# A change to a kernel

A Trainium2 kernel in raw Bass for eight cores. Each change is traced through the code before it is run; then its result is given, and at the end why.

## The inputs

The reference program's inputs, by name, type and shape, before any split over the cores:

~~~text
L0_attn_x: float32 [16, 2048, 1024]
L0_attn_conv_w: float32 [1024, 7]
L0_attn_norm1_w: float32 [1024]
L0_attn_norm2_w: float32 [1024]
L0_attn_Wdecay: float32 [1024, 1024]
L0_attn_bdecay: float32 [1024]
L0_attn_Wgate: float32 [1024, 1024]
L0_attn_bgate: float32 [1024]
L0_attn_state_scale: float32 []
L0_attn_Wk: float32 [1024, 256]
L0_attn_M: float32 [256, 256]
L0_attn_Wmem: float32 [256, 1024]
L0_attn_mem_scale: float32 []
L0_attn_Wc: float32 [3072, 1024]
L0_attn_bc: float32 [1024]
L0_attn_Wup: float32 [1024, 4096]
L0_attn_Wg: float32 [1024, 4096]
L0_attn_Wdown: float32 [4096, 1024]
L0_ffn_gate_W: float32 [1024, 8]
L0_ffn_W1: float32 [8, 1024, 512]
L0_ffn_b1: float32 [8, 512]
L0_ffn_W2: float32 [8, 512, 1024]
L0_ffn_b2: float32 [8, 1024]
L0_ffn_Ws1: float32 [1024, 512]
L0_ffn_bs1: float32 [512]
L0_ffn_Ws2: float32 [512, 1024]
L0_ffn_bs2: float32 [1024]
L0_ffn_route_scale: float32 []
~~~

## The kernel

This version passes the check below. Parts that the changes do not touch are left out, as marked.

~~~python
import numpy as np
from collections import Counter
from contextlib import ExitStack
import concourse.bass as bass
import concourse.mybir as mybir
from concourse.bass_utils import run_bass_kernel_spmd
F32 = mybir.dt.float32
BF16 = mybir.dt.bfloat16
I32 = mybir.dt.int32
AF = mybir.ActivationFunctionType
ALU = mybir.AluOpType
AX = mybir.AxisListType
P = 128
T = 2048
NSEQ = 2
D = 1024
DC = D // P
FT = 512
NF = T // FT
NTILE = T // P
TPF = FT // P
DM = 256
DF = 4096
E = 8
H = 512
HP = 8
NT = NSEQ * NTILE
NB = NSEQ * NF
# ... lines 29 to 31 left out
KB = 1024
TJ = NTILE * 2 + 7
NJ = NSEQ * TJ
TJ4 = (TJ + 3) // 4 * 4
SB0 = 16512
ROUTE_AT = 4
ROUTE_STEPS = 15
RANK_AT = ROUTE_AT + 3
TOK_AT = ROUTE_AT + ROUTE_STEPS
# ... lines 41 to 46 stand in the diff
class Waits:
# ... lines 48 to 50 left out
    def wait_ge(self, sem, value):
        if value > self.seen.get(sem.name, 0):
            self.eng.wait_ge(sem, value)
            self.seen[sem.name] = value
# ... lines 55 to 57 left out
        self.sem = sem
        self.n = 0
    def step(self, inst):
        self.n += 1
        inst.then_inc(self.sem, 1)
    def sync(self):
        if self.n:
            self.w.wait_ge(self.sem, self.n)
class Region:
    def __init__(self, nc, base):
        self.nc = nc
        self.at = base
    def take(self, name, shape, dt=F32):
        size = 2 if dt == BF16 else 4
        n = size * int(np.prod(shape[1:]))
        t = self.nc.alloc_sbuf_tensor_at(name, list(shape), dt, offset=self.at)
        self.at += (n + 31) // 32 * 32
        assert self.at <= 229344, (name, self.at)
        return t
def build():
    nc = bass.Bass("TRN2", target_bir_lowering=False)
    def din(name, shape, dt=F32):
        return nc.dram_tensor(name, list(shape), dt, kind="ExternalInput").ap()
    x_in = din("x", [NSEQ, T, D])
    y_out = nc.dram_tensor("y", [NSEQ, T, D], F32, kind="ExternalOutput").ap()
# ... lines 83 to 95 left out
    def scratch(name, shape, dt):
        return nc.dram_tensor(name, shape, dt, kind="Internal").ap()
    scr_w = scratch("scr_w", [NCH, P, 4096], BF16)
    scr_h2T = scratch("scr_h2T", [NB, P, DC, FT], BF16)
    scr_mix = scratch("scr_mix", [NSEQ, T, D], F32)
    scr_x1 = scratch("scr_x1", [NSEQ, T, D], F32)
# ... lines 102 to 108 stand in the diff
    tri_i = const("tri_i", np.triu(np.ones((P, P)), 1))
    pcol_i = const("pcol_i", np.arange(P).reshape(P, 1))
# ... lines 111 to 117 stand in the diff
        def sem(name):
            return es.enter_context(nc.semaphore(name))
        keep = Region(nc, SB0)
        eye_f = keep.take("eye_f", [P, P])
# ... lines 122 to 125 left out
        consts = keep.take("consts", [P, 8])
        n1w = keep.take("n1w", [P, DC]); n2w = keep.take("n2w", [P, DC])
        bd_c = keep.take("bdcol", [P, DC]); bg_c = keep.take("bgcol", [P, DC])
        cw_c = keep.take("cwcol", [P, DC * 7])
# ... lines 130 to 135 stand in the diff
        mvz = keep.take("mvz", [P, TPF, 2]); rz = keep.take("rz", [P, TPF])
        mvx = keep.take("mvx", [P, TPF, 2]); rx = keep.take("rx", [P, TPF])
        ve = keep.take("ve", [P, 2, TPF]); neghalf = keep.take("neghalf", [P, TPF])
        at_gt = keep.at
# ... lines 140 to 151 stand in the diff
        G2 = [keep.take(f"G2_{s}", [P, NTILE, 1]) for s in range(NSEQ)]
        SL1 = [keep.take(f"SL1_{s}", [P, NTILE], I32) for s in range(NSEQ)]
        SL2 = [keep.take(f"SL2_{s}", [P, NTILE], I32) for s in range(NSEQ)]
        TE = [keep.take(f"TE{s}", [P, TJ4], I32) for s in range(NSEQ)]
# ... lines 156 to 163 left out
        ab.at = max(ab.at, top + 50 * KB)
        at_wc = ab.at
        Wc1V = ab.take("Wc1V", [P, DC, D], BF16); Wc2V = ab.take("Wc2V", [P, DC, D], BF16)
        at_y = ab.at
        YV = ab.take("YV", [P, 2, D], BF16)
        bcb = ab.take("bcb", [P, D])
# ... lines 170 to 176 left out
        kT = ab.take("kT", [P, 2, FT], BF16)
        locT = ab.take("locT", [P, DC, FT], BF16)
        stT = ab.take("stT", [P, DC, FT], BF16)
        at_h2 = ab.at
        h2 = ab.take("h2", [P, TPF, D], BF16)
        h2Tst = ab.take("h2Tst", [P, DC, FT], BF16)
# ... lines 183 to 185 left out
        xr = ab.take("xr", [P, 8, D])
# ... lines 187 to 211 left out
        rt = Region(nc, at_g)
        hsT = [rt.take(f"hsT{i}", [P, 4, FT], BF16) for i in range(4)]
        rt = Region(nc, at_s)
        xgT = [rt.take(f"xgT{i}", [P, DC, P], BF16) for i in range(2)]
        yev = [rt.take(f"yev{i}", [P, D]) for i in range(2)]
        Ws2V = rt.take("Ws2V", [P, 4, D], BF16)
        assert rt.at <= at_b
        rt = Region(nc, at_c)
# ... lines 220 to 224 left out
        x1b = rt.take("x1b", [P, D])
# ... lines 226 to 230 left out
        x1L = [Region(nc, at_c + 4 * KB * i).take(f"x1L_{i}", [P, D]) for i in range(5)]
        xsP = Region(nc, page_at[4]).take("xsP", [P, DC, FT], BF16)
        rt = Region(nc, at_c)
# ... lines 234 to 238 left out
        over = rt.take("over", [P, E, NTILE]); nt = rt.take("nt", [P, E, 1]); incl = rt.take("incl", [P, E, 1])
        past = rt.take("past", [P, TJ4, E]); tj = rt.take("tj", [P, TJ4])
        assert rt.at <= at_c + 8 * KB
        rt = Region(nc, at_c)
        onp = rt.take("onp", [P, 2 * NTILE, P], BF16)
# ... lines 244 to 251 stand in the diff
            return pp[b // 2][:, (b % 2) * FT:(b % 2 + 1) * FT]
        def bankb(b, half_):
            return bank(b).bitcast(BF16)[:, half_ * FT:(half_ + 1) * FT]
        pairs = (pp[2], pp[3])
        def half(ap, hh):
            return ap[:, hh * FT:(hh + 1) * FT]
        def rows(dram, G):
            return dram[G // NTILE, (G % NTILE) * P:(G % NTILE + 1) * P, :]
# ... lines 260 to 268 left out
        wz_in = [sem(f"wz_in{i}") for i in range(2)]
# ... lines 270 to 276 stand in the diff
        k_acc = sem("k_acc"); kT_ready = sem("kT_ready")
        XT_acc = sem("XT_acc"); XT_ready = sem("XT_ready"); Y_acc = sem("Y_acc"); Y_ready = sem("Y_ready")
        comb_acc = sem("comb_acc"); mixed_ready = sem("mixed_ready")
        sq_ready = sem("sq_ready"); r2_ready = sem("r2_ready"); h2_ready = sem("h2_ready")
        h2T_acc = sem("h2T_acc"); h2T_ready = sem("h2T_ready")
        mix_out = [sem(f"mix_out{i}") for i in range(4)]
        h2T_out = sem("h2T_out")
# ... lines 284 to 294 left out
        logit_acc = sem("logit_acc"); lg_ready = sem("lg_ready"); score_ready = sem("score_ready")
# ... lines 296 to 306 left out
        y_st = [sem(f"y_st{i}") for i in range(2)]
# ... lines 308 to 310 left out
        x1b_in = sem("x1b_in")
        out_ready = sem("out_ready"); out_ready_pool = sem("out_ready_pool")
        y_out_done = [sem(f"y_out_done{i}") for i in range(3)]; y_out_doneL = [sem(f"y_out_doneL{i}") for i in range(5)]
# ... lines 314 to 319 left out
        def x1_landed(w):
            for i in range(TPF):
                w.wait_ge(x1_out[i], 16 * NB)
# ... lines 323 to 335 stand in the diff
            if i < NTILE:
                return yb1[i % 3], yb2[i % 2], yb_in[i % 3], 32 * (i // 3 + 1)
            q = i - NTILE
            return yb1L[q % 5], yb2L[q % 5], ybL_in[q % 5], 32 * (q // 5 + 1)
        def sum_pair(i):
            return pp[3] if i < NTILE or i % 2 == 0 else pp[2]
        def sync_program(sp):
# ... lines 343 to 348 stand in the diff
                    w.wait_ge(gu_acc, 2 * FC * (b - 1))
                else:
                    w.wait_ge(conv_acc, 2 * NB)
                    w.wait_ge(k_acc, 2 * NB)
                if b == 1:
                    w.wait_ge(comb_acc, 2 * NT)
                sp.dma_start(out=h2Tin[b % 2][:], in_=scr_h2T[b]).then_inc(h2Tin_in[b % 2], 16)
            def load_chunk(n):
                if n < 4:
                    w.wait_ge(zz_acc, 2 * DC * NB)
                elif n < RING:
                    w.wait_ge(conv_acc, 2 * NB)
# ... lines 361 to 364 left out
                sp.dma_start(out=ring[n % RING][:], in_=scr_w[n % NCH]).then_inc(ring_in[n % RING], 16)
            for dst, src in ((eye_f[:], eye_i), (cw_c[:], cw_i)):
                sp.dma_start(out=dst, in_=src).then_inc(eye_in, 16)
            for tt in range(TPF):
                load_x(tt)
            for dst, src in ((n1w[:], n1w_i), (n2w[:], n2w_i), (bd_c[:], bd_i), (bg_c[:], bg_i), (sscol[:], ss_i),
# ... lines 371 to 376 stand in the diff
                if F == NB - 1:
# ... lines 378 to 380 left out
                for G in range(F * TPF, (F + 1) * TPF):
                    w.wait_ge(mixed_ready, 2 * (G + 1))
                    sp.dma_start(out=rows(scr_mix, G), in_=xr[:, G % 8]).then_inc(mix_out[G % 4], 16)
                if F + 2 < NB:
                    for G in range(F * TPF, (F + 1) * TPF):
# ... lines 386 to 393 stand in the diff
            def load_xs(b, dst):
                w.wait_ge(xnT_out, 16 * (b + 1))
                sp.dma_start(out=dst, in_=scr_xnT[b]).then_inc(xs_in[b % NF], 16)
            def store_xnT(b):
# ... lines 398 to 400 left out
                sp.dma_start(out=scr_xnT[b], in_=xnT[:]).then_inc(xnT_out, 16)
            for b in range(NB):
                if b > 0:
                    load_h2T(b)
# ... lines 405 to 410 stand in the diff
                        load_page(r // 6)
                    if b == NB - 1:
                        if r == 4:
                            w.wait_ge(tok_ready, 1)
                            sp.dma_start(out=Ws1V[:], in_=scr_e[16].rearrange("p (c n) -> p c n", c=DC)).then_inc(ws1_in, 16)
# ... lines 416 to 432 left out
            w.wait_ge(xn_ready, NT - 2)
# ... lines 434 to 436 left out
            w.wait_ge(x1_ready, NT)
            load_page(15)
            x1_landed(w)
# ... lines 440 to 462 stand in the diff
                if i in (NTILE, NTILE + TPF):
# ... lines 464 to 473 stand in the diff
            w = Waits(pool)
# ... lines 475 to 481 left out
            pool.dma_start(out=WmV[:], in_=kcn(Wmem)).then_inc(wmem_in, 16)
            pool.dma_start(out=M_b[:], in_=kcn(M_i)).then_inc(wmem_in, 16)
# ... lines 484 to 509 left out
            def block_rstd(F):
# ... lines 511 to 516 left out
                pool.tensor_tensor(R1c[:, s], ve[:, 1], neghalf[:], ALU.pow).then_inc(rstd_ready, 1)
            block_rstd(0)
            halo(0)
            for F in range(NB):
                if F:
                    w.wait_ge(halo_ready, F + 1)
                    for r in range((F - 1) * 5, min(F * 5, NCH)):
# ... lines 524 to 533 stand in the diff
                    own.step(pool.tensor_scalar_add(SQc[:, G:G + 1], SQc[:, G:G + 1], D * 1e-6))
# ... lines 535 to 537 left out
            def cast_page(i):
# ... lines 539 to 541 left out
                elif i < 16:
                    hc, hh = (i - 8) // 2, (i - 8) % 2
# ... lines 544 to 580 left out
            for b in range(NB + 1):
# ... lines 582 to 586 left out
                for tt in range(TPF):
# ... lines 588 to 590 left out
                    else:
                        w.wait_ge(h2_ready, NT)
                        for i in range(4):
                            w.wait_ge(mix_out[i], 16 * NB)
                    pool.dma_start(out=zb[:, tt], in_=rows(scr_mix, G)).then_inc(mix_in[tt], 16)
                    if tt < 2:
                        pool.dma_start(out=xb[:, tt], in_=rows(x_in, G)).then_inc(xres_in[tt], 16)
                if 1 <= b <= 5:
                    for i in range(18 * (b - 1) // 5, 18 * b // 5):
                        cast_page(i)
# ... lines 601 to 626 stand in the diff
                own.step(pool.tensor_scalar_add(ro[:, sl], mvo[:, sl, 1:2], 1e-5))
                own.sync()
                own.step(pool.tensor_tensor(ro[:, sl], ro[:, sl], neghalf[:, 0:1], ALU.pow))
# ... lines 630 to 643 stand in the diff
                w.wait_ge(normed_ready, i + 1)
                x1_in(w, q)
                pool.tensor_tensor(y1[:], y1[:], x1L[q % 5][:], ALU.add).then_inc(out_ready_pool, 1)
# ... lines 647 to 672 stand in the diff
                for ci in range(2):
                    for tt in range(TPF):
                        c = 2 * p + ci
                        i = pe.transpose(bankb(b0, ci)[:, tt * P:(tt + 1) * P], src[:, tt, c * P:(c + 1) * P],
                                         eye_b[:])
                return i
            def turn_x(F):
                w.wait_ge(hn_ready, TPF * (F + 1))
                for p in range(4):
                    b0 = (2, 3, 0, 1)[p]
# ... lines 683 to 703 left out
            def convolve(F, g):
                w.wait_ge(halo_ready, F + 1)
                w.wait_ge(dve_setup, N_SETUP)
                if g:
                    w.wait_ge(loc_ready, F * DC + 4)
                elif F > 0:
                    w.wait_ge(mixed_ready, 2 * TPF * F)
                for s in range(7):
                    for ci in range(4):
                        c = 4 * g + ci
                        for r in range(4):
                            rs = slice(32 * r, 32 * r + 32)
                            i = pe.matmul(bank(4 + r)[32 * ci:32 * ci + 32, :], diags[rs, c * 7 + 6 - s],
# ... lines 717 to 722 stand in the diff
                w.wait_ge(kT_ready, 2)
# ... lines 724 to 743 left out
            for F in range(NB):
                w.wait_ge(hT_ready, DC * (F + 1))
                for u, (kind, c) in enumerate(UNITS):
                    pair_emptied(F, u - 2)
                    b0 = 2 * (u % 2)
# ... lines 749 to 758 left out
                    elif kind == "k":
                        if F == 0:
                            w.wait_ge(wk_in, 16)
                        for j in range(2):
                            for kc in range(DC):
                                i = pe.matmul(bank(b0 + j), WkV[:, kc, j * P:(j + 1) * P], hT[:, kc, HP:HP + FT],
                                              start=(kc == 0), stop=(kc == DC - 1))
                            i.then_inc(k_acc, 1)
                    elif F:
                        turn_h2(F - 1, c, (b0, b0 + 1))
# ... lines 769 to 796 stand in the diff
                for p in range(4):
                    turn_rows(xnr, 4 + p, p).then_inc(xnT_acc, 1)
            def logits(b):
# ... lines 800 to 809 left out
                i.then_inc(logit_acc, 1)
            def rank(s, b0):
                w.wait_ge(picks_ready, s + 1)
                w.wait_ge(route_in, 64)
                for k, tab in enumerate((tri, ones_p)):
                    i = pe.matmul(bank(b0)[:, k * P:(k + 1) * P], tab[:], picks[:].rearrange("p e t -> p (e t)"),
                                  start=True, stop=True)
                i.then_inc(rank_acc, 1)
# ... lines 818 to 825 stand in the diff
            for b in range(NB):
# ... lines 827 to 830 left out
                for fc in range(FC):
# ... lines 832 to 834 left out
                    if b == NF + 2 and fc == 1:
                        w.wait_ge(tok_ready, 1)
                    for kind in range(2):
# ... lines 838 to 840 left out
                        for kc in range(DC):
# ... lines 842 to 848 stand in the diff
                    if b > 0 and fc == 22:
                        turn_xn(b - 1)
                    if b > 0 and fc == 31:
                        logits(b - 1)
                if b == 0:
                    w.wait_ge(h2T_ready, DC * NB)
# ... lines 855 to 1004 left out
        def vector_program(v):
# ... lines 1006 to 1024 left out
            def row_stats(G):
                tt = G % TPF
                w.wait_ge(x_land[G % 8], 16 * (G // 8 + 1))
                for hh in range(2):
                    own.step(v.bn_stats(bns[:, tt, hh], half(xr[:, G % 8], hh)))
                own.sync()
                if tt == 0 and G:
                    w.wait_ge(rstd_ready, G // TPF)
                i = v.bn_aggr(mv[:, tt], bns[:, tt])
                if tt < TPF - 1:
                    own.step(i)
                else:
                    i.then_inc(var_ready, 1)
            def block_stats(F):
                s = slice(F * TPF, (F + 1) * TPF)
                w.wait_ge(rstd_ready, F + 1)
                own.step(v.tensor_scalar_mul(S1c[:, s], S1c[:, s], float((1 + 1e-6) ** -0.5)))
                own.step(v.scalar_tensor_tensor(NMRc[:, s], mv[:, :, 0], -1.0, R1c[:, s], ALU.mult, ALU.mult))
                own.sync()
                v.scalar_tensor_tensor(NMSc[:, s], mv[:, :, 0], -1.0, S1c[:, s],
                                       ALU.mult, ALU.mult).then_inc(stats_ready, 1)
# ... lines 1046 to 1067 left out
            v.tensor_scalar_mul(n2w[:], n2w[:], float(np.sqrt(D))).then_inc(dve_setup, 1)
            for F in range(NB):
# ... lines 1070 to 1073 left out
                    own.sync()
# ... lines 1075 to 1094 stand in the diff
                own.sync()
# ... lines 1096 to 1129 left out
            def spread(a, b_):
                return bass.broadcast_tensor_aps(a, b_)
# ... lines 1132 to 1149 left out
            def route(s, step):
# ... lines 1151 to 1172 left out
                elif step == 4:
                    w.wait_ge(rank_acc, s + 1)
                    v.tensor_copy(rk[:].rearrange("p k n -> p (k n)"),
                                  bank(0 if s == 0 else 7)[:, 0:2 * P]).then_inc(rank_copied, 1)
                    w.wait_ge(rank_copied, s + 1)
# ... lines 1178 to 1184 stand in the diff
                    own.step(v.reduce_sum(nt[:, :, 0], over[:], axis=AX.X))
# ... lines 1186 to 1197 left out
                elif step == 6:
                    slot_of(0, SL1[s], oh1)
                    slot_of(1, SL2[s], oh2)
                    v.tensor_copy(TE[s][:], tj[:]).then_inc(slots_ready, 1)
# ... lines 1202 to 1205 left out
                elif step == 8:
                    own.step(v.reduce_sum(til[:, :, 0], ge[:], axis=AX.X))
                    own.sync()
# ... lines 1209 to 1222 stand in the diff
                    if step < ROUTE_STEPS - 1:
                        own.step(i)
                    else:
                        i.then_inc(ones_ready, 1)
# ... lines 1227 to 1237 stand in the diff
                    w.wait_ge(silu_ready, N + 1)
                    w.wait_ge(gu_acc, 2 * N + 2)
                    v.tensor_mul(gT[:, fc, :], slu[fc % 2][:], bank(2 * (fc % 2) + 1)).then_inc(ff_ready, 1)
# ... lines 1241 to 1295 left out
            for n in range(NJ):
# ... lines 1297 to 1302 left out
                if n == 0:
                    for c in range(4, DC):
                        w.wait_ge(xnT_acc, 4 * (NB - 1) + c // 2 + 1)
                        w.wait_ge(xnT_out, 16 * (NB - 1))
# ... lines 1307 to 1312 left out
                    summed((n - SUM_AT) // 2 - 1, 2)
# ... lines 1314 to 1320 stand in the diff
            w = Waits(s)
            own = Chain(w, act_own)
            n = Counter()
            def normed(F):
                for tt in range(TPF):
                    G = F * TPF + tt
                    w.wait_ge(stats_ready, F + 1)
                    if F > 0:
                        w.wait_ge(xT_acc, 4 * F)
                    s.activation(hn[:, tt], xr[:, G % 8], AF.Identity, bias=NMSc[:, G:G + 1],
                                 scale=S1c[:, G:G + 1]).then_inc(hn_ready, 1)
            def take_x(F):
                for c in range(DC):
                    w.wait_ge(xT_acc, 4 * F + c // 2 + 1)
                    w.wait_ge(halo_ready, F + 1)
                    if F > 0:
                        w.wait_ge(scan_ready, DC * F)
                    s.activation(hT[:, c, HP:], bankb((2, 3, 0, 1)[c // 2], c % 2), AF.Identity,
                                 scale=n1w[:, c:c + 1]).then_inc(hT_ready, 1)
# ... lines 1340 to 1353 left out
            def normed2(G):
                for hh in range(2):
                    w.wait_ge(mixed_ready, 2 * G + hh + 1)
                F, tt = G // TPF, G % TPF
                if F > 0:
                    w.wait_ge(h2T_acc, 4 * F)
                elif tt == 0:
                    w.wait_ge(Y_acc, 4)
                s.activation(h2[:, tt], xr[:, G % 8], AF.Square, accum_out=SQc[:, G:G + 1]).then_inc(sq_ready, 1)
                w.wait_ge(r2_ready, G + 1)
                s.activation(h2[:, tt], xr[:, G % 8], AF.Identity, scale=R2c[:, G:G + 1]).then_inc(h2_ready, 1)
# ... lines 1365 to 1369 left out
            for F in range(NB):
                for u, (kind, c) in enumerate(UNITS):
                    b0 = 2 * (u % 2)
                    if kind == "zz":
# ... lines 1374 to 1377 left out
                        w.wait_ge(zz_acc, 2 * N + 1)
# ... lines 1379 to 1394 stand in the diff
                            s.copy(kT[:, j], bank(b0 + j)).then_inc(kT_ready, 1)
                    elif F:
                        take_h2(F - 1, c, (b0, b0 + 1))
                scaled_state(F, 6)
                if F == 0:
                    for p in range(4):
                        w.wait_ge(XT_acc, p + 1)
                        s.copy(XT[:, 2 * p:2 * p + 2, :].rearrange("p a b -> p (a b)"),
                               bank((2, 3, 0, 1)[p])).then_inc(XT_ready, 1)
                    for p in range(4):
                        w.wait_ge(Y_acc, p + 1)
                        s.activation(half(YV[:, p // 2], p % 2), bank(4 + p), AF.Identity,
                                     scale=mscol[:]).then_inc(Y_ready, 1)
# ... lines 1408 to 1417 stand in the diff
                if b:
                    w.wait_ge(xnT_out, 16 * b)
                s.copy(xnT[:, c], bankb(4 + c // 2, c % 2)).then_inc(xnT_ready, 1)
            def scores(q):
                w.wait_ge(lg_ready, NF * (q + 1))
                if q:
                    w.wait_ge(tok_ready, 1)
                    w.wait_ge(sh1_acc, 4 * NF)
                s.activation(sc[:], lg[:], AF.Sigmoid).then_inc(score_ready, 1)
            for b in range(NB):
                for fc in range(FC):
                    N = b * FC + fc
                    w.wait_ge(gu_acc, 2 * N + 1)
# ... lines 1431 to 1437 stand in the diff
                        take_xn(b - 1, fc - 22)
                if b == NF:
                    scores(0)
            def take_shared(b, hcs=range(4)):
                for hc in hcs:
                    w.wait_ge(sh1_acc, 4 * b + hc + 1)
                    s.activation(hsT[b % NF][:, hc, :], bank(2 + hc % 2), AF.Gelu,
                                 bias=bs1c[:, hc:hc + 1]).then_inc(hs_ready, 1)
# ... lines 1446 to 1530 left out
        return np.ascontiguousarray(a, dtype=f32)
# ... lines 1532 to 1572 left out
~~~

## The check

Each version is built for the chip and then run in the instruction-level simulator with its race detector on. The run must end, and the outputs must be finite and agree with the reference within bounds. A version can fail by a data race, a semaphore race, a deadlock, NaN or inf, wrong values, a read of memory that it has not written, or a refusal by the build. The simulator fills memory that was never written with NaN and refuses most reads of bytes that still belong to an earlier tile.

## Change 1, to the kernel above

~~~diff
--- before.py
+++ after.py
@@ -41,6 +41,8 @@
 SUM_AT = TJ + 5
 UNITS = [("zz", 0), ("zz", 1), ("zz", 2), ("k", 0), ("zz", 3), ("zz", 4), ("h2", 0), ("zz", 5), ("h2", 1),
          ("zz", 6), ("zz", 7)]
+MIX = [(0, 0, 16), (1, 0, 10), (0, 16, 18), (1, 10, 18), (2, 0, 18), (3, 0, 18)]
+LOC_AT = {2: (0, 0), 3: (0, 2), 5: (1, 0), 6: (1, 2)}
 NXG = 4
 IN_TURN = [(tt, step) for tt in range(TPF) for step in range(5)]
 SKEWED = sorted(IN_TURN, key=lambda p: (2 * p[0] + p[1], p[0]))
@@ -102,7 +104,7 @@
     scr_xn = [scratch(f"scr_xn{s}", [T, D], BF16) for s in range(NSEQ)]
     scr_xnT = scratch("scr_xnT", [NB, P, DC, FT], BF16)
     scr_e = scratch("scr_e", [18, P, 4096], BF16)
-    scr_y = [scratch(f"scr_y{s}", [TJ * P, D], F32) for s in range(NSEQ)]
+    scr_y = [scratch(f"scr_y{s}", [2 * T + TJ * P, D], F32) for s in range(NSEQ)]
     def const(name, a):
         return nc.inline_tensor(np.ascontiguousarray(a, dtype=np.float32), name).ap()
     eye_i = const("eye_i", np.eye(P))
@@ -111,7 +113,7 @@
     prow_i = const("prow_i", np.tile(np.arange(P) - P, (P, 1)))
     wrev_i = const("wrev_i", np.tile(np.arange(E, 0, -1), (P, 1)))
     mask_i = const("mask_i", np.tile(np.arange(E * NTILE) % NTILE > 0, (P, 1)))
-    full_i = const("full_i", np.tile(np.arange(NTILE) * P, (P, 1)))
+    full_i = const("full_i", np.tile(np.arange(2 * NTILE) * P, (P, 1)))
     jrow_i = const("jrow_i", np.tile(np.arange(TJ4), (P, 1)))
     es = ExitStack()
     with es:
@@ -130,6 +132,7 @@
         sscol = keep.take("sscol", [P, 1]); mscol = keep.take("mscol", [P, 1]); rscol = keep.take("rscol", [P, 1])
         bns = keep.take("bns", [P, TPF, 2, 6]); mv = keep.take("mv", [P, TPF, 2])
         carA = keep.take("carA", [P, DC]); carC = keep.take("carC", [P, DC])
+        at_st = keep.at
         S1c = keep.take("S1c", [P, NT]); R1c = keep.take("R1c", [P, NT])
         NMSc = keep.take("NMSc", [P, NT]); NMRc = keep.take("NMRc", [P, NT])
         SQc = keep.take("SQc", [P, NT]); R2c = keep.take("R2c", [P, NT])
@@ -140,12 +143,15 @@
         tri = keep.take("tri", [P, P], BF16); ones_p = keep.take("ones_p", [P, P], BF16)
         gateW_b = keep.take("gateW_b", [P, DC, E], BF16)
         wrev = keep.take("wrev", [P, 1, E]); mask = keep.take("mask", [P, E * NTILE])
-        full = keep.take("full", [P, 1, NTILE]); jrow = keep.take("jrow", [P, TJ4, 1])
+        full = keep.take("full", [P, 1, 2 * NTILE]); jrow = keep.take("jrow", [P, TJ4, 1])
         pcol = keep.take("pcol", [P, 1]); prow = keep.take("prow", [P, 1, P], BF16)
         lg = keep.take("lg", [P, NTILE, E])
         GT = Region(nc, at_gt).take("GT", [E + 1, 8 * P], BF16)
         assert at_gt + 2 * KB <= keep.at
         TOK = [keep.take(f"TOK{s}", [P, TJ], I32) for s in range(NSEQ)]
+        rt = Region(nc, at_st)
+        DST = [rt.take(f"DST{s}", [P, TJ], I32) for s in range(NSEQ)]
+        assert rt.at <= at_st + 4 * 4 * NT
         bs1c = keep.take("bs1c", [P, 4]); b2s = keep.take("b2s", [E + 1, D], BF16)
         b1z = keep.take("b1z", [P, H], BF16)
         G1 = [keep.take(f"G1_{s}", [P, NTILE, 1]) for s in range(NSEQ)]
@@ -244,8 +250,8 @@
         slf = rt.take("slf", [P, 2, NTILE, 1])
         til = rt.take("til", [P, 2 * NTILE, 1]); rem = rt.take("rem", [P, 2 * NTILE, 1])
         ge = rt.take("ge", [P, 2 * NTILE, TJ4], BF16)
-        ont = rt.take("ont", [P, 2, NTILE, 2, TJ], BF16)
-        tokf = rt.take("tokf", [P, TJ])
+        ont = rt.take("ont", [P, 2 * NTILE, 3, TJ], BF16)
+        dest = rt.take("dest", [P, TJ]); spare = rt.take("spare", [P, TJ]); held = rt.take("held", [P, TJ])
         assert rt.at <= at_hg
         pp = [es.enter_context(nc.psum_tensor(f"pp{i}", [P, 1024], F32)) for i in range(4)]
         def bank(b):
@@ -270,7 +276,7 @@
         wk_in = sem("wk_in"); wmem_in = sem("wmem_in"); wc_in = sem("wc_in")
         x_land = [sem(f"x_land{i}") for i in range(8)]
         var_ready = sem("var_ready"); rstd_ready = sem("rstd_ready")
-        scaled_ready = sem("scaled_ready"); res_ready = sem("res_ready"); stats_ready = sem("stats_ready"); hn_ready = sem("hn_ready"); halo_ready = sem("halo_ready")
+        stats_ready = sem("stats_ready"); hn_ready = sem("hn_ready"); halo_ready = sem("halo_ready")
         xT_acc = sem("xT_acc"); hT_ready = sem("hT_ready")
         zz_acc = sem("zz_acc"); sig_ready = sem("sig_ready"); scan_ready = sem("scan_ready")
         st_ready = sem("st_ready"); conv_acc = sem("conv_acc"); loc_ready = sem("loc_ready")
@@ -323,13 +329,11 @@
         def xnrows_landed(w, b):
             for i in range(TPF):
                 w.wait_ge(xnrow_out[i], 16 * b)
+        def by_dve(i):
+            return i < NTILE or i % 4 == 3
         def added(w, i):
-            if i < NTILE:
-                w.wait_ge(out_ready, i + 1)
-            elif i % 2:
-                w.wait_ge(out_ready, NTILE + (i - NTILE) // 2 + 1)
-            else:
-                w.wait_ge(out_ready_pool, (i - NTILE) // 2 + 1)
+            n = sum(by_dve(k) == by_dve(i) for k in range(i + 1))
+            w.wait_ge(out_ready if by_dve(i) else out_ready_pool, n)
         def x1_in(w, q):
             w.wait_ge(x_land[q % 5], 16 * (NT // 8 + q // 5 + 1))
         def sum_bufs(i):
@@ -343,6 +347,9 @@
             w = Waits(sp)
             def load_x(G):
                 sp.dma_start(out=xr[:, G % 8], in_=rows(x_in, G)).then_inc(x_land[G % 8], 16)
+            def store_h2T(F):
+                w.wait_ge(h2T_ready, DC * (F + 1))
+                sp.dma_start(out=scr_h2T[F], in_=h2Tst[:]).then_inc(h2T_out, 16)
             def load_h2T(b):
                 w.wait_ge(h2T_out, 16 * (b + 1))
                 if b >= 2:
@@ -371,6 +378,7 @@
                              (mscol[:], ms_i), (rscol[:], rs_i), (bcb[:], bc_i), (wrev[:, 0], wrev_i),
                              (mask[:], mask_i), (full[:, 0], full_i), (jrow[:, :, 0], jrow_i), (pcol[:], pcol_i), (bs1c[:], bs1_i)):
                 sp.dma_start(out=dst, in_=src).then_inc(consts_in, 16)
+            w.wait_ge(wmem_in, 48)
             for tt in range(TPF):
                 load_x(TPF + tt)
             for F in range(NB):
@@ -386,8 +394,8 @@
                         w.wait_ge(mix_out[G % 4], 16 * (G // 4 + 1))
                         w.wait_ge(h2_ready, G + 1)
                         load_x(G + 8)
-                w.wait_ge(h2T_ready, DC * (F + 1))
-                sp.dma_start(out=scr_h2T[F], in_=h2Tst[:]).then_inc(h2T_out, 16)
+                if F < NB - 1:
+                    store_h2T(F)
             def load_page(i):
                 w.wait_ge(cast_e, 16 * 18)
                 sp.dma_start(out=page[i][:], in_=scr_e[i]).then_inc(w1_in if i < 8 else w2_in, 16)
@@ -405,6 +413,8 @@
                 for n in range(max(b * NCH, RING), (b + 1) * NCH):
                     r = n % NCH
                     load_chunk(n)
+                    if b == 0 and r == 8:
+                        store_h2T(NB - 1)
                     if b > 0 and r == 18:
                         store_xnT(b - 1)
                     if b == NB - 2 and r % 6 == 0:
@@ -440,23 +450,57 @@
             w.wait_ge(xn_ready, NT)
             load_page(14)
             store_xnT(NB - 1)
-            for n in range(NJ):
-                if n == RANK_AT:
-                    w.wait_ge(logit_acc, NB)
-                    w.wait_ge(xnT_out, 16 * NB)
-                    sp.dma_start(out=Ws2V[:], in_=scr_e[17].rearrange("p (c n) -> p c n", c=4)).then_inc(ws2_in, 16)
-                w.wait_ge(y_copied, 2 * (n + 1))
-                sp.dma_start(out=scr_y[n // TJ][(n % TJ) * P:(n % TJ + 1) * P, :], in_=yev[n % 2][:]).then_inc(y_st[n % 2], 16)
+            w.wait_ge(h_acc, RANK_AT)
+            w.wait_ge(logit_acc, NB)
+            w.wait_ge(xnT_out, 16 * NB)
+            sp.dma_start(out=Ws2V[:], in_=scr_e[17].rearrange("p (c n) -> p c n", c=4)).then_inc(ws2_in, 16)
+            def load_sum(i):
+                s, t = i // NTILE, i % NTILE
+                y1, y2, landed, _ = sum_bufs(i)
+                last = (s + 1) * TJ
+                for k in range(2):
+                    w.wait_ge(y_st[k], 16 * ((last + 1 - k) // 2))
+                if s == 0:
+                    w.wait_ge(tok_ready, 2)
+                    if i >= 3:
+                        w.wait_ge(y_out_done[i % 3], 16 * (i // 3))
+                    if i >= 2:
+                        w.wait_ge(sum2_ready, i - 1)
+                else:
+                    w.wait_ge(h_acc, NJ)
+                    if t >= 5:
+                        w.wait_ge(y_out_doneL[t % 5], 16 * (t // 5))
+                for k, y in enumerate((y1, y2)):
+                    sp.dma_start(out=y[:], in_=scr_y[s][k * T + t * P:k * T + (t + 1) * P, :]).then_inc(landed, 16)
+            def load_x1(i):
+                if i < NTILE:
+                    if i:
+                        added(w, i - 1)
+                    sp.dma_start(out=x1b[:], in_=rows(scr_x1, i)).then_inc(x1b_in, 16)
+                else:
+                    q = i - NTILE
+                    if q >= 5:
+                        added(w, i - 5)
+                    sp.dma_start(out=x1L[q % 5][:], in_=rows(scr_x1, i)).then_inc(x_land[q % 5], 16)
+            def store_out(i):
+                added(w, i)
+                done = y_out_done[i % 3] if i < NTILE else y_out_doneL[(i - NTILE) % 5]
+                sp.dma_start(out=rows(y_out, i), in_=sum_bufs(i)[0][:]).then_inc(done, 16)
+            load_sum(0)
+            load_sum(1)
+            load_x1(0)
+            for i in range(NTILE):
+                if i + 2 < NTILE:
+                    load_sum(i + 2)
+                store_out(i)
+                if i + 1 < NTILE:
+                    load_x1(i + 1)
             w.wait_ge(h_acc, NJ)
             load_xs(5, xsL[1][:])
-            def load_x1(i):
-                q = i - NTILE
-                if q >= 5:
-                    added(w, i - 5)
-                sp.dma_start(out=x1L[q % 5][:], in_=rows(scr_x1, i)).then_inc(x_land[q % 5], 16)
             for i in range(3):
                 w.wait_ge(y_out_done[i], 16 * ((NTILE + 2 - i) // 3))
-            w.wait_ge(sum2_ready, NTILE)
+            for i in range(NTILE, NTILE + 5):
+                load_sum(i)
             for i in range(NTILE, NTILE + 5):
                 load_x1(i)
             for i in range(NTILE, NT):
@@ -464,10 +508,11 @@
                     b = i // TPF + 2
                     w.wait_ge(sh1_acc, 4 * (b - 1))
                     load_xs(b, xsL[b % 2][:])
-                added(w, i)
-                sp.dma_start(out=rows(y_out, i), in_=sum_bufs(i)[0][:]).then_inc(y_out_doneL[(i - NTILE) % 5], 16)
+                store_out(i)
                 if i + 5 < NT:
                     load_x1(i + 5)
+                if i > NTILE and i + 4 < NT:
+                    load_sum(i + 4)
             for i in range(5):
                 w.wait_ge(y_out_doneL[i], 16 * ((NTILE + 4 - i) // 5))
         def gpsimd_program(pool):
@@ -524,10 +569,6 @@
                         cast_chunk(r)
                 if F + 1 < NB:
                     block_rstd(F + 1)
-                for G in range(F * TPF, (F + 1) * TPF):
-                    w.wait_ge(scaled_ready, G + 1)
-                    pool.tensor_tensor(xr[:, G % 8], xr[:, G % 8], bcb[:], ALU.add).then_inc(res_ready, 1)
-                if F + 1 < NB:
                     halo(F + 1)
                 for G in range(F * TPF, (F + 1) * TPF):
                     w.wait_ge(sq_ready, G + 1)
@@ -601,26 +642,12 @@
                 if b == NB - 1:
                     for n in range(NXG):
                         gather_x(n)
-            def load_sum(i):
-                s, t = i // NTILE, i % NTILE
-                y1, y2, landed, _ = sum_bufs(i)
-                last = (s + 1) * TJ
-                for k in range(2):
-                    w.wait_ge(y_st[k], 16 * ((last + 1 - k) // 2))
-                if s == 0:
-                    w.wait_ge(tok_ready, 2)
-                    if i >= 3:
-                        w.wait_ge(y_out_done[i % 3], 16 * (i // 3))
-                    if i >= 2:
-                        w.wait_ge(sum2_ready, i - 1)
-                else:
-                    w.wait_ge(h_acc, NJ)
-                    if t >= 5:
-                        w.wait_ge(y_out_doneL[t % 5], 16 * (t // 5))
-                for y, SL in ((y1, SL1), (y2, SL2)):
-                    pool.indirect_dma_start(out=y[:], out_offset=None, in_=scr_y[s],
-                                            in_offset=bass.IndirectOffsetOnAxis(ap=SL[s][:, t:t + 1], axis=0)
-                                            ).then_inc(landed, 16)
+            def scatter_y(n):
+                s = n // TJ
+                w.wait_ge(y_copied, 2 * (n + 1))
+                pool.indirect_dma_start(
+                    out=scr_y[s], out_offset=bass.IndirectOffsetOnAxis(ap=DST[s][:, n % TJ:n % TJ + 1], axis=0),
+                    in_=yev[n % 2][:], in_offset=None).then_inc(y_st[n % 2], 16)
             def sum_scale(i):
                 sl = i % 2
                 w.wait_ge(varo_ready, i + 1)
@@ -630,14 +657,6 @@
                 own.step(pool.tensor_scalar_mul(nmo[:, sl], mvo[:, sl, 0:1], -1.0))
                 own.sync()
                 pool.tensor_tensor(nmo[:, sl], nmo[:, sl], ro[:, sl], ALU.mult).then_inc(ro_ready, 1)
-            def load_x1(i):
-                x1_landed(w)
-                if i:
-                    w.wait_ge(out_ready, i)
-                pool.dma_start(out=x1b[:], in_=rows(scr_x1, i)).then_inc(x1b_in, 16)
-            def store_out(i):
-                added(w, i)
-                pool.dma_start(out=rows(y_out, i), in_=sum_bufs(i)[0][:]).then_inc(y_out_done[i % 3], 16)
             def add_x1(i):
                 q = i - NTILE
                 y1 = sum_bufs(i)[0]
@@ -647,26 +666,17 @@
             for n in range(NJ):
                 if n + NXG < NJ:
                     gather_x(n + NXG)
+                if n >= 2:
+                    scatter_y(n - 2)
                 i, odd = (n - SUM_AT) // 2, (n - SUM_AT) % 2
-                if -1 <= i < NTILE - 1 and not odd:
-                    load_sum(i + 1)
-                if 0 <= i <= NTILE and odd:
-                    if i < NTILE:
-                        sum_scale(i)
-                    if i >= 1:
-                        store_out(i - 1)
-                    if i < NTILE:
-                        load_x1(i)
-            for i in range(NTILE, NTILE + 4):
-                load_sum(i)
+                if 0 <= i < NTILE and odd:
+                    sum_scale(i)
+            scatter_y(NJ - 2)
+            scatter_y(NJ - 1)
             for i in range(NTILE, NT):
                 sum_scale(i)
-                if i > NTILE and i + 3 < NT:
-                    load_sum(i + 3)
-                if i % 2:
+                if i > NTILE and not by_dve(i - 1):
                     add_x1(i - 1)
-            for i in range(3):
-                w.wait_ge(y_out_done[i], 16 * ((NTILE + 2 - i) // 3))
         def tensor_program(pe):
             w = Waits(pe)
             def turn_rows(src, b0, p):
@@ -717,6 +727,26 @@
                                           hT[rs, c, HP - s:HP + FT - s], start=(s == 0), stop=(s == 6),
                                           tile_position=(32 * r, 32 * ci))
                 i.then_inc(conv_acc, 1)
+            def mix(F, tt, k0, k1):
+                G = F * TPF + tt
+                pt = pairs[tt % 2]
+                if tt == 0:
+                    w.wait_ge(loc_ready, DC * (F + 1))
+                    w.wait_ge(kT_ready, 2 * (F + 1))
+                elif G >= 2 and k0 == 0:
+                    w.wait_ge(mixed_ready, 2 * (G - 1))
+                for kc in range(k0, k1):
+                    if kc < 8:
+                        lhs, rhs = locT[:, kc, tt * P:(tt + 1) * P], Wc1V[:, kc]
+                    elif kc < 10:
+                        lhs, rhs = kT[:, kc - 8, tt * P:(tt + 1) * P], YV[:, kc - 8]
+                    else:
+                        w.wait_ge(st_ready, F * DC + kc - 9)
+                        lhs, rhs = stT[:, kc - 10, tt * P:(tt + 1) * P], Wc2V[:, kc - 10]
+                    for hh in range(2):
+                        i = pe.matmul(half(pt, hh), lhs, half(rhs, hh), start=(kc == 0), stop=(kc == 17))
+                        if kc == 17:
+                            i.then_inc(comb_acc, 1)
             def fold_memory():
                 w.wait_ge(wmem_in, 48)
                 w.wait_ge(sig_ready, 2 * DC)
@@ -769,28 +799,10 @@
                 if F == 0:
                     fold_memory()
                     w.wait_ge(wc_in, 32)
-                for tt in range(TPF):
-                    G = F * TPF + tt
-                    pt = pairs[tt % 2]
-                    if tt == 0:
-                        w.wait_ge(loc_ready, DC * (F + 1))
-                        w.wait_ge(kT_ready, 2 * (F + 1))
-                    elif G >= 2:
-                        w.wait_ge(mixed_ready, 2 * (G - 1))
-                    for kc in range(18):
-                        if kc < 8:
-                            lhs, rhs = locT[:, kc, tt * P:(tt + 1) * P], Wc1V[:, kc]
-                        elif kc < 10:
-                            lhs, rhs = kT[:, kc - 8, tt * P:(tt + 1) * P], YV[:, kc - 8]
-                        else:
-                            w.wait_ge(st_ready, F * DC + kc - 9)
-                            lhs, rhs = stT[:, kc - 10, tt * P:(tt + 1) * P], Wc2V[:, kc - 10]
-                        for hh in range(2):
-                            i = pe.matmul(half(pt, hh), lhs, half(rhs, hh), start=(kc == 0), stop=(kc == 17))
-                            if kc == 17:
-                                i.then_inc(comb_acc, 1)
-                    if tt == 1 and F + 1 < NB:
+                for tt, k0, k1 in MIX:
+                    if tt == 3 and F + 1 < NB:
                         turn_x(F + 1)
+                    mix(F, tt, k0, k1)
             def turn_xn(b):
                 w.wait_ge(xn_ready, TPF * (b + 1))
                 w.wait_ge(z_added, 8 * (b + 1))
@@ -818,8 +830,7 @@
             def fill_slots(s, b0):
                 w.wait_ge(ones_ready, s + 1)
                 for kt in range(2 * NTILE):
-                    i = pe.matmul(bank(b0)[:, 0:2 * TJ], onp[:, kt],
-                                  ont[:, kt // NTILE, kt % NTILE].rearrange("p a j -> p (a j)"),
+                    i = pe.matmul(bank(b0)[:, 0:3 * TJ], onp[:, kt], ont[:, kt].rearrange("p a j -> p (a j)"),
                                   start=(kt == 0), stop=(kt == 2 * NTILE - 1))
                 i.then_inc(tok_acc, 1)
             w.wait_ge(h2T_ready, DC * (NB - 1))
@@ -842,7 +853,7 @@
                             i = pe.matmul(bank(2 * (fc % 2) + kind), wv[:, kc, (fc % 4) * P:(fc % 4 + 1) * P],
                                           src[:, kc, :], start=(kc == 0), stop=(kc == DC - 1))
                         i.then_inc(gu_acc, 1)
-                    if b == 0 and fc == 3:
+                    if b == 0 and fc == 5:
                         w.wait_ge(mixed_ready, 2 * NT)
                         turn_h2(NB - 1, 0, (4, 5))
                         turn_h2(NB - 1, 1, (6, 7))
@@ -1075,20 +1086,22 @@
                 if F == 0:
                     w.wait_ge(dve_setup, N_SETUP)
                 for c in range(DC):
-                    if c in (0, 4) and F + 1 < NB:
-                        for tt in range(c // 2, c // 2 + 2):
-                            row_stats((F + 1) * TPF + tt)
                     decay(F, c)
-                    if c == 5 and F + 1 < NB:
-                        block_stats(F + 1)
-                own.sync()
+                if F + 1 < NB:
+                    for tt in range(TPF):
+                        row_stats((F + 1) * TPF + tt)
                 for tt in range(TPF):
                     G = F * TPF + tt
+                    w.wait_ge(hn_ready, G + 1)
+                    own.step(v.scalar_tensor_tensor(xr[:, G % 8], xr[:, G % 8], R1c[:, G:G + 1], bcb[:],
+                                                    ALU.mult, ALU.add))
+                    if tt == 0 and F + 1 < NB:
+                        block_stats(F + 1)
+                    own.sync()
                     for hh in range(2):
                         w.wait_ge(comb_acc, 2 * G + hh + 1)
-                        w.wait_ge(res_ready, G + 1)
-                        v.tensor_add(half(xr[:, G % 8], hh), half(pairs[tt % 2], hh),
-                                     half(xr[:, G % 8], hh)).then_inc(mixed_ready, 1)
+                        v.scalar_tensor_tensor(half(xr[:, G % 8], hh), half(pairs[tt % 2], hh), NMRc[:, G:G + 1],
+                                               half(xr[:, G % 8], hh), ALU.add, ALU.add).then_inc(mixed_ready, 1)
             def finish(b, tt, step):
                 G = b * TPF + tt
                 seq, g = G // NTILE, G % NTILE
@@ -1178,7 +1191,7 @@
                     own.step(v.tensor_tensor_scan(cum[:].rearrange("p e t -> p (e t)"), mask[:], rk[:, 1], 0.0,
                                                   ALU.mult, ALU.add))
                     own.sync()
-                    own.step(v.tensor_tensor(over[:], *spread(cum[:, :, NTILE - 1:NTILE], full[:]), ALU.is_gt))
+                    own.step(v.tensor_tensor(over[:], *spread(cum[:, :, NTILE - 1:NTILE], full[:, :, 0:NTILE]), ALU.is_gt))
                     own.step(v.tensor_tensor(base[:].rearrange("p e t -> p (e t)"),
                                              cum[:].rearrange("p e t -> p (e t)"), rk[:, 1], ALU.subtract))
                     own.sync()
@@ -1209,14 +1222,12 @@
                     own.step(v.scalar_tensor_tensor(rem[:, :, 0], til[:, :, 0], -float(P),
                                                     slf[:].rearrange("p k t o -> p (k t o)"), ALU.mult, ALU.add))
                 elif step == 9:
-                    own.step(v.tensor_tensor(ont[:, :, :, 0].rearrange("p k t j -> p (k t) j"),
-                                             ge[:, :, 0:TJ], ge[:, :, 1:TJ + 1], ALU.subtract))
-                    own.sync()
-                    own.step(v.tensor_scalar_mul(ont[:, :, :, 1], ont[:, :, :, 0], pcol[:]))
+                    own.step(v.tensor_tensor(ont[:, :, 2], ge[:, :, 0:TJ], ge[:, :, 1:TJ + 1], ALU.subtract))
+                    own.sync()
+                    own.step(v.tensor_scalar_mul(ont[:, :, 1], ont[:, :, 2], pcol[:]))
                 elif step == 10:
-                    for k in range(2):
-                        own.step(v.tensor_tensor(ont[:, k, :, 0], *spread(
-                            ont[:, k, :, 0], full[:].rearrange("p o t -> p t o")), ALU.mult))
+                    own.step(v.tensor_tensor(ont[:, :, 0], *spread(ont[:, :, 2], full[:].rearrange("p o t -> p t o")),
+                                             ALU.mult))
                 elif step < ROUTE_STEPS:
                     q = slice(8 * (step - 11), 8 * (step - 10))
                     i = v.tensor_tensor(onp[:, q], *spread(prow[:], rem[:, q]), ALU.is_equal)
@@ -1227,11 +1238,24 @@
                 else:
                     w.wait_ge(tok_acc, s + 1)
                     pt = bank(3 if s == 0 else 7)
-                    own.step(v.tensor_copy(tokf[:], pt[:, 0:TJ]))
-                    own.sync()
-                    own.step(v.tensor_tensor(tokf[:], tokf[:], pt[:, TJ:2 * TJ], ALU.add))
-                    own.sync()
-                    v.tensor_copy(TOK[s][:], tokf[:]).then_inc(tok_ready, 1)
+                    own.step(v.tensor_copy(dest[:], pt[:, 0:TJ]))
+                    own.step(v.tensor_scalar(spare[:], jrow[:, 0:TJ, 0], float(P), pcol[:], ALU.mult, ALU.add))
+                    own.sync()
+                    own.step(v.tensor_tensor(dest[:], dest[:], pt[:, TJ:2 * TJ], ALU.add))
+                    own.step(v.tensor_scalar_add(spare[:], spare[:], float(2 * T)))
+                    own.sync()
+                    own.step(v.tensor_scalar(held[:], dest[:], float(T), float(-T), ALU.is_ge, ALU.mult))
+                    own.step(v.tensor_copy(ge[:, 0, 0:TJ], pt[:, 2 * TJ:3 * TJ]))
+                    own.sync()
+                    own.step(v.tensor_tensor(held[:], held[:], dest[:], ALU.add))
+                    own.step(v.scalar_tensor_tensor(tj[:, 0:TJ], ge[:, 0, 0:TJ], -1.0, spare[:], ALU.mult, ALU.mult))
+                    own.sync()
+                    own.step(v.tensor_copy(TOK[s][:], held[:]))
+                    own.step(v.tensor_tensor(spare[:], spare[:], tj[:, 0:TJ], ALU.add))
+                    own.sync()
+                    own.step(v.tensor_tensor(dest[:], dest[:], spare[:], ALU.add))
+                    own.sync()
+                    v.tensor_copy(DST[s][:], dest[:]).then_inc(tok_ready, 1)
             for b in range(NB):
                 for fc in range(FC):
                     N = b * FC + fc
@@ -1314,7 +1338,7 @@
             for i in range(NTILE, NT):
                 summed(i, 0)
                 summed(i, 1)
-                if i > NTILE and i % 2 == 0:
+                if i > NTILE and by_dve(i - 1):
                     summed(i - 1, 2)
             summed(NT - 1, 2)
         def scalar_program(s):
@@ -1379,16 +1403,13 @@
                         s.activation(dk[z][:, 1:], bank(b0), AF.Sigmoid, bias=bd_c[:, c:c + 1]).then_inc(sig_ready, 1)
                         w.wait_ge(zz_acc, 2 * N + 2)
                         s.activation(gt[z][:], bank(b0 + 1), AF.Sigmoid, bias=bg_c[:, c:c + 1]).then_inc(sig_ready, 1)
-                        if c % 4 >= 2:
-                            w.wait_ge(conv_acc, 2 * F + c // 4 + 1)
-                            for r in (2 * (c % 4) - 4, 2 * (c % 4) - 3):
-                                s.copy(locT[:, 4 * (c // 4) + r], bank(4 + r)).then_inc(loc_ready, 1)
+                        if c in LOC_AT:
+                            q, r0 = LOC_AT[c]
+                            w.wait_ge(conv_acc, 2 * F + q + 1)
+                            for r in (r0, r0 + 1):
+                                s.copy(locT[:, 4 * q + r], bank(4 + r)).then_inc(loc_ready, 1)
                         if c >= 2:
                             scaled_state(F, c - 2)
-                        if c in (4, 5):
-                            for G in range(F * TPF + 2 * c - 8, F * TPF + 2 * c - 6):
-                                s.activation(xr[:, G % 8], xr[:, G % 8], AF.Identity, bias=NMRc[:, G:G + 1],
-                                             scale=R1c[:, G:G + 1]).then_inc(scaled_ready, 1)
                     elif kind == "k":
                         for j in range(2):
                             w.wait_ge(k_acc, 2 * F + j + 1)
@@ -1408,10 +1429,9 @@
                 scaled_state(F, 7)
                 if F + 1 < NB:
                     normed(F + 1)
-                normed2(F * TPF)
-                if F + 1 < NB:
-                    take_x(F + 1)
-                for tt in range(1, TPF):
+                for tt in range(TPF):
+                    if tt == 2 and F + 1 < NB:
+                        take_x(F + 1)
                     normed2(F * TPF + tt)
             def take_xn(b, c):
                 w.wait_ge(xnT_acc, 4 * b + c // 2 + 1)
@@ -1431,7 +1451,7 @@
                     if N >= 2:
                         w.wait_ge(ff_ready, N - 1)
                     s.activation(slu[fc % 2][:], bank(2 * (fc % 2)), AF.Silu).then_inc(silu_ready, 1)
-                    if b == 0 and fc == 3:
+                    if b == 0 and fc == 5:
                         take_h2(NB - 1, 0, (4, 5))
                         take_h2(NB - 1, 1, (6, 7))
                     if b and 22 <= fc < 30:
~~~

### Trace

1. Hunks in order.
- MIX and LOC_AT tables added.
- scr_y grows to 2T + TJ·P rows; `full` goes from 16 to 32 columns.
- DST0/DST1 overlay S1c..NMSc at `at_st`.
- `ont` becomes [P,32,3,39]; `dest`, `spare`, `held` replace `tokf`.
- scaled_ready and res_ready go; `by_dve` is new and `added` is rewritten.
- SP: `store_h2T`, a wmem_in wait, the last h2T store moved to b=0, r==8; load_sum, load_x1 and store_out move here.
- Pool: residual add removed, `scatter_y` replaces the indirect gathers.
- PE: mix split, turn_x later, fill_slots 3·TJ wide, the last turn_h2 at fc 5.
- DVE: residual formed here, row_stats later, routing steps 9, 10 and the last changed, tail split.
- ACT: LOC_AT copies, scaling removed, take_x at tt 2, take_h2 at fc 5.

2. Space. DST: 39·4 = 156, padded 160, two = 320 bytes; the assert allows 4·4·32 = 512. `ont` is 32·3·39·2 = 7488 bytes against 4992, and the two extra fp32 rows add 320, so the scratch grows by 2816. onp 8192 + slf, til, rem 384 + ge 2560 + ont 7488 + 480 = 19104 bytes. `at_hg` is left out, so that limit cannot be formed; x1L takes 20480 bytes from the same `at_c`.

3. Can DST overwrite live statistics? DST0 covers S1c and part of R1c; DST1 the rest of R1c and part of NMSc. ACT reads S1c and NMSc in `normed`, each counted by hn_ready, and DVE now waits `hn_ready, G + 1` up to 32. Pool's R1c writes reach DVE through rstd_ready. R1c's last reads are DVE's own, stepped and synced. NMRc, at 384 to 512, is untouched.

4. Residual arithmetic. Old: R1·x + NMR, then + bcb, then + PSUM. New: `xr*R1c + bcb`, then `(pairs + NMRc) + xr`. The sum is equal. The second instruction has one PSUM tensor, one SBUF tensor and a [P,1] scalar, legal on DVE. The in-place write comes after hn_ready, hence after ACT's read; DVE's own write is closed by `own.sync()` before the read. DVE must see bcb landed: its set-up reads n2w, from the same consts_in group, though the wait itself is left out.

5. Could the statistics for F+1 stall? At F=0 row_stats(1) reads rows 4..7, loaded after `w.wait_ge(wmem_in, 48)`, the count PE also needs in fold_memory. var_ready reaches 2, Pool's block_rstd(1) gives rstd_ready 2, block_stats(1) gives stats_ready 2, ACT normed(1) gives hn_ready 8, PE's turn_x(1) runs before mix tt=3. None of this needs tt=3. At middle F=3, row_stats(4) needs rows loaded after h2_ready of block 2, which is earlier. At F=7 the branches are skipped. Pool's halo(F+1) now precedes only its sq_ready work; its own waits are left out, but it no longer sits behind residual adds.

6. MIX. tt 0 covers 0..16 and 16..18, tt 1 covers 0..10 and 10..18, tt 2 and 3 whole. The open groups are on pp[2] and pp[3], so no bank is shared; `start` occurs only at kc 0. By the Trainium skill's PSUM page, a first matmul clears bits only in its own bank, so interleaving is safe. Before tt 2, `mixed_ready, 2*(G-1)` with G=4F+2 is 8F+2, both halves of row 4F evacuated. tt 3 asks 8F+4. tt 0 relies on loc_ready 8(F+1), meaning banks 4..7 have been copied after convolve, itself behind mixed_ready 8F. ACT's take_x comes after normed2 of tt 0 and 1, both available before turn_x. No cycle.

7. LOC_AT. Group 0 stays at c 2,3. Group 1 moves to c 5,6, waiting conv_acc 2F+2. Does PE issue convolve(F,1) early enough? Its position is left out. While ACT stands at zz 5 it has already emptied that pair, so PE can reach zz 6 (u=9, needing u=7). A convolve after zz 7 would lock. The call cannot be read; the printed loc_ready F·8+4 wait is met at c=3.

8. The moved h2T store. It fires only if RING ≤ 8; RING is left out, and `elif n < RING` only shows it above 4. PE's fc 5 lies in the second group of four fc, whose chunks precede the store. h2T_ready 64 comes from take_h2 at fc 5 on ACT, matched by turn_h2 at fc 5 on PE, neither waiting for the store. load_h2T(7) waits h2T_out 128 later.

9. Routing values. Column 0 is `full` times the mask: kt·128, up to 3968 = 31·128, exact in bf16. Column 1 is pcol ≤ 127; column 2 is 0 or 1. Matmul width is 117 fp32, within one bank. dest = k·2048 + token; `held` subtracts 2048 where dest ≥ 2048, giving the token. An empty slot has dest 0 and mask 0, so DST = 4096 + 128j + p, at most 9087 of 9088 rows. A filled slot cancels spare. Destinations are unique, as the Trainium skill's DMA page requires for scatter. Both choices of every token fill rows 0..4095, which the sums read as k·T + t·P.

10. The last routing step writes `tj`, which shares bytes with onp (both regions start at `at_c`, 8 KiB). Does PE still read onp? `w.wait_ge(tok_acc, s + 1)` follows its last matmul. `ge` lies outside onp. Every dependent pair has an own.sync between; TOK's copy is synced before the instruction that increments tok_ready. The third PSUM read also precedes tok_ready, which guards the bank's reuse at b = NF+2.

11. jrow and pcol are now read in the last step, and GT overlays them: offsets are full to 1312, jrow to 1472, pcol to 1504, under GT's 2048. GT's writer is left out. If it waits only for ones_ready, this is a race; if for tok_ready, or if it runs on DVE behind an own.sync that covers these reads, it closes.

12. Scatter. At Pool trip n, gather n+4 comes, then scatter n−2. The yev slot of n frees on scatter n−2's y_st, so successive increments of one y_st do not overlap. Gather n+4 may wait on work on tile n, which needs at most scatters n−4 or n−3, already issued. Last trips: 76 and 77 after the loop. For s=0 load_sum asks 320 and 304: 20 even, 19 odd tiles. For s=1 it asks 39·16 on each. Two scatters may be in flight into one scr_y, on distinct rows; a detector treating the whole tensor as written would object, and nothing printed settles that.

13. Sums on SP. load_sum(0) needs scatter 38, issued at trip 40; DVE first consumes at n=44. load_sum(2) needs sum2_ready 1, load_sum(3) y_out_done[0] 16; store_out(0) is issued before it. x1b is reloaded only after `added`. `x1_landed(w)` stands earlier on SP. Removing `sum2_ready, NTILE` leaves y_out_done, which implies all 16 DVE results, hence the yb2 reads.

14. Tail. Five sums are preloaded (16..20); trip 17 loads 21 after store 16, and trip 27 loads 31. by_dve: 19, 23, 27, 31 on DVE, the rest on Pool one trip later; row 31 is closed by `summed(NT - 1, 2)`. Row 16 needs varo for row 17, already loaded. `added(19)` counts 17 on out_ready and matches.

15. Ws2V now waits h_acc 7 instead of y_copied 14, keeping logit_acc and xnT_out. Earlier SP waits on xn_ready and x1_ready cover DVE's FFN work; the region's former owner is left out.

16. Weighing: no certain fault in printed lines. The riskiest new accesses are `tj` over onp, closed by the tok_acc wait, and the scatter, closed by unique DST rows and y_st counts. The residual risks are GT over jrow/pcol and a coarse detector on the scatters, both possible races. A pass is forecast.

Verdict before the run: it passes the check (chance of passing: 68 in 100).

### Result

The version passed the check. It also gave the right result on a Trainium2 chip.

## Why change 1 passed

A near version failed with a semaphore race:

~~~text
SemaphoreRace: SP (I-256) waits for semaphore $112 wc_in >= 16, which can be met by Pool (I-1103) (incremented it to 16) and also by Pool (I-1104) (incremented it to 32): on hardware the wait may pass after either.
~~~

From that version to this one:

~~~diff
--- before.py
+++ after.py
@@ -379,5 +379,5 @@
                              (mask[:], mask_i), (full[:, 0], full_i), (jrow[:, :, 0], jrow_i), (pcol[:], pcol_i), (bs1c[:], bs1_i)):
                 sp.dma_start(out=dst, in_=src).then_inc(consts_in, 16)
-            w.wait_ge(wc_in, 16)
+            w.wait_ge(wmem_in, 48)
             for tt in range(TPF):
                 load_x(TPF + tt)
~~~

The near version broke at the single SP line added before block 1's rows load: `w.wait_ge(wmem_in, 48)`. In the near version that line was `w.wait_ge(wc_in, 16)`.

`wc_in` is raised by two increments of 16, Pool I-1103 to 16 and Pool I-1104 to 32. PE waits for the full count, `w.wait_ge(wc_in, 32)`. A wait for 16 on that semaphore names neither of the two. The message says so: the wait "can be met by Pool (I-1103)" and "also by Pool (I-1104)", and on hardware may pass after either. The Trainium skill's DMA page gives the ground: DMAs through one engine are not ordered at completion, and increments of two DMAs in flight on one semaphore can fill each other's count.

`wmem_in` at 48 is a count that PE's `fold_memory` already waits for with `w.wait_ge(wmem_in, 48)`. Two of its DMAs are printed (`WmV`, `M_b`); the third stands in left-out lines. If three DMAs of 16 are its whole total, which is likely, 48 can be met only when all have landed, whichever ends last. The clean run agrees.

The rest of the change, such as the scatter through `DST`, drew no report in the same run.

The trace in hindsight. The forecast was right, but the trace did not test the deciding line for a semaphore race. Step 5 only matched `w.wait_ge(wmem_in, 48)` with the count in `fold_memory`; it did not ask whether 48 is the full total or whether several increments could meet it.

Unproven, though not shown false: step 12, "needs at most scatters n−4 or n−3, already issued". At trip n, gather n+4 comes before scatter n−2, so the scatters issued by then end at n−3; that suffices as long as the gather waits on nothing that itself needs scatter n−2, such as the writing of tile n into `yev`. The gather's waits are left out, so the step could not prove this; the run ended without a deadlock.

Steps 2, 7, 8, 11 and 15 rested on left-out lines. The pass settles, for the checker, the GT overlay of step 11, the convolve order of step 7 and the scatter detector doubt of step 12.

To carry over. When a DMA start is gated by a new wait on a semaphore that several DMAs raise, check that the awaited value is the total of every increment that nothing orders after the wait or after the increments that the wait counts, because a partial count does not say which DMA landed.
